# A change to a kernel

A Trainium2 kernel in raw Bass. Each change is traced through the code before it is run; then its result is given, and at the end why.

## The inputs

From the reference program:

~~~python
kernel_name = 'mk_macaron_d1_jaxref_r4_9efb2f'
~~~

The reference program's inputs, by name, type and shape:

~~~text
L0_attn_x: float32 [4, 512, 1024]
L0_attn_wq_a: float32 [384, 1024]
L0_attn_q_norm_w: float32 [384]
L0_attn_wq_b: float32 [6144, 384]
L0_attn_wkv_a: float32 [192, 1024]
L0_attn_kv_norm_w: float32 [128]
L0_attn_wkv_b: float32 [8192, 128]
L0_attn_wo: float32 [1024, 4096]
L0_ffn_router_w: float32 [8, 1024]
L0_ffn_router_b: float32 [8]
L0_ffn_A: float32 [8, 16, 1024]
L0_ffn_Bm: float32 [8, 1024, 16]
~~~

## The kernel

This version passes the check below. Parts that the changes do not touch are left out, as marked.

~~~python
from contextlib import ExitStack
import concourse.bass as bass
from concourse import mybir
ALU = mybir.AluOpType
ACT = mybir.ActivationFunctionType
F32 = mybir.dt.float32
F32R = mybir.dt.float32r
AX_X = mybir.AxisListType.X
P = 128
MASKED = -1.0e30
LN_EPS = 1e-5
RMS_EPS = 1e-6
def build_macaron(nc, x, wzkv, qnorm, kvnorm, wqn, wpe, wk, wv, wo, ra, rb, bm,
                  c_ident, c_mask, c_tri, c_tok, c_pos, kept_out, kept_q, out):
    TOK, D = x.shape
    SEQ = c_pos.shape[2]
    NPAIR = TOK // SEQ // 2
    NT = 2 * SEQ // P
    HT = NT // 2
    PAIR = 2 * SEQ
    KD = D // P
    NH, _, QL = wqn.shape
    KQ = QL // P
    L = wk.shape[2]
    RO = c_tok.shape[2]
    ZK = QL + L + RO
    NG = NH // 2
    E = rb.shape[0]
    R = (ra.shape[1] - E) // E
    ER = E * R
    RA = E + ER
    NS = SEQ // P
    HALF = 512
    QSCALE = float((P + RO) ** -0.5)
    FFN_SCALE = 0.5 * 8.0 / R
# ... lines 36 to 38 left out
    HQ = P // 2
    def keys_of(u, i):
        return max(P, HQ * (4 * u + i + 1))
    def blocks_of(u, i):
        return (4 * u + i) // 2 + 1
    def poff(u, i):
        return P * sum(blocks_of(u, n) for n in range(i))
    F0 = [0, NT, 3 * NT]
    NF = [NT, 2 * NT, NT]
    U0 = [0, 2 * NT, 5 * NT]
    LAT = [True, True, False]
    NPRE = 3
    def lat_pair(s):
        return s
    def slot_of(p, t):
        return (t + (NT - NPRE) * p) % NT
# ... lines 55 to 59 left out
    def target(s, i):
        if s == 1 and i >= NT:
            return slot_of(1, i - NT)
        return slot_of(1, i) if s == 2 else i
    with ExitStack() as ctx:
        def sb(name, shape, dt=F32):
            return ctx.enter_context(nc.sbuf_tensor(name, shape, dt))
        def sem(name):
            return ctx.enter_context(nc.semaphore(name))
# ... lines 69 to 121 left out
        NB = 3
# ... lines 123 to 157 left out
        def pre(t):
            return [xpre[:, :], pos_tab[:, :, :].rearrange("p a n -> p (a n)"), stage(S1 - D, D)][t]
        def x_of(s, i):
            src = source(s, i)
            return pre(src[1]) if isinstance(src, tuple) else xacc[:, src, :]
        ps = ctx.enter_context(nc.psum_tensor("ps", [P, 8, HALF], F32))
        ZH = ZK // 2
        def bx(u):
            even = u % 2 == 0 or any(U0[s] + NF[s] <= u < U0[s] + NF[s] + NT for s in range(3) if LAT[s])
            return (ps[:, 0:2, :] if even else ps[:, 3:5, :]).rearrange("p a b -> p (a b)")
        bh = ps[:, 2, 0:2 * RA]
        def bkk(n):
            return ps[:, 2 if n % NT < 5 else 6, 0:P]
        bzs = [ps[:, 3 + n, 0:ZH] for n in range(2)]
        def bout(f):
            return ps[:, 3:5, :] if f >= F0[2] + 2 and f % 2 == 0 else ps[:, 5:7, :]
        bhw = ps[:, 7, :]
        bt = ps[:, 7, :]
        def by_head(ap):
            return ap.rearrange("p (t h s) -> p h t s", h=2, s=HQ)
        def by_tile(ap):
            return ap.rearrange("p (t s) -> p t s", s=HQ)
        def bank_s(i):
            return ps[:, i % 2, :]
        def bank_t(i):
            return ps[:, 2 + i % 2, :]
        bank_pv = ps[:, 4, :]
        bank_q = ps[:, 5, :]
        def bank_y(j):
            return ps[:, 6 + j % 2, :]
        def bank_m(name, first):
            return bank_y({"m1": 0, "m3": 1}[name]) if first and name in ("m1", "m3") else bank_q
# ... lines 190 to 197 left out
        wl_in = [sem(f"wl_in{n}") for n in range(NB)]
        wl_hi = sem("wl_hi")
        wl_lo = sem("wl_lo")
        pool_chain = sem("pool_chain")
        h_read = sem("h_read")
# ... lines 203 to 207 left out
        bm_lo = sem("bm_lo")
        x_in = [sem(f"x_in{j}") for j in range(NT)]
        ln_chain = sem("ln_chain")
        xm_in = sem("xm_in")
        pre_chain = sem("pre_chain")
        ln_rstd = sem("ln_rstd")
        xn_ready = sem("xn_ready")
        xt_done = sem("xt_done")
        xt_hi = sem("xt_hi")
        xt_lo = sem("xt_lo")
        h_done = sem("h_done")
        gate_chain = sem("gate_chain")
        gate_exp = sem("gate_exp")
        hw_ready = sem("hw_ready")
        hwt_done = sem("hwt_done")
        hwt_hi = sem("hwt_hi")
        hwt_lo = sem("hwt_lo")
        ffn_done = sem("ffn_done")
        ffn_added = sem("ffn_added")
        half_done = sem("half_done")
        half_added = sem("half_added")
        stored = [sem(f"stored{t}") for t in range(NT)]
        zk_done = sem("zk_done")
        ssq_ready = sem("ssq_ready")
        rms_chain = sem("rms_chain")
        rms_ready = sem("rms_ready")
        tok_chain = sem("tok_chain")
        zck_ready = sem("zck_ready")
        zckt_done = sem("zckt_done")
        lat_hi = sem("lat_hi")
        lat_lo = sem("lat_lo")
        wq_in = sem("wq_in")
        wpe_in = sem("wpe_in")
        wq_kept = sem("wq_kept")
        wo_kept = sem("wo_kept")
        q_back = [sem(f"q_back{h}") for h in range(2)]
        o_back = [sem(f"o_back{n}") for n in range(2)]
        wo_in = sem("wo_in")
        wpe_hi = sem("wpe_hi")
        wpe_lo = sem("wpe_lo")
        scores_done = sem("scores_done")
        masked = sem("masked")
        max_ready = sem("max_ready")
        exp_done = sem("exp_done")
        rec_ready = sem("rec_ready")
        prob_ready = sem("prob_ready")
        pt_done = sem("pt_done")
        pt_hi = sem("pt_hi")
        pt_lo = sem("pt_lo")
        q_full = sem("q_full")
        q_act = sem("q_act")
        q_dve = sem("q_dve")
        swap_in = sem("swap_in")
        rope_chain = sem("rope_chain")
        rope_ready = sem("rope_ready")
        qst_in = sem("qst_in")
        pv_done = sem("pv_done")
        o_hi = sem("o_hi")
        o_lo = sem("o_lo")
        y_done = sem("y_done")
        y_added = sem("y_added")
        block = ctx.enter_context(nc.Block())
        GATE_STEPS = 11
        def mom_of(s, i):
            return mom_pre[:, i - NT] if taken_early(s, i) else mom[:, i % NT]
        def lat_at(s, i):
            if not LAT[s]:
                return []
            at = [{1: (0,), 2: (1, 2), 5: (3, 4), 6: (5, 6, 7)},
                  {5: (0,), 6: (1,), 7: (2,), 9: (3,), 10: (4,), 11: (5,), 13: (6,), 14: (7,)}][s]
            return [s * KD + k for k in at.get(i, ())]
        def mom_at(s, i):
            return [i + 4] if s == 0 and i + 4 < NF[0] else []
        def taken_early(s, i):
            return s == 1 and i >= NT
        def chain_n(u):
            return u - NT if u >= U0[1] + 2 * NT else u
        EARLY = list(reversed(range(NT)))
        def early_tile(g, k):
            n = (g - NG + 2) * 4 + k
            return n, EARLY[n]
        def first_lats(s, i):
            if not LAT[s]:
                return []
            return [{6: [0], 7: [1]}, {14: [0]}][s].get(i, [])
        def slot_n(p, g, k):
            return (p * NG + g) * 4 + k
        def settle(eng):
            eng.sem_inc(settled, 1)
        FILLS = [{
            "front":  [None, None, "m2", None],
            "output": [None, "q3", "m3", "w1"],
            "second": [None, "m0", "pe0", "q0"],
            "first":  ["pe1", None, None, None],
            "third":  ["q2", None, "w0", "q1"],
            "values": [None, "m1", None, None],
        }] + [{
            "second": [None, "q2", None, "q0"],
            "first":  ["pe1", None, "pe0", None],
            "third":  [None, "q3", None, "q1"],
        }] * (NPAIR - 1)
        FIRST = [["pf1", "q2", "m1", "q3", "m3", "m0", "m2", "pe0", "w0", "w1", "q0", "q1"]] \
            + [["pf1", "q2", "q3", "pe0", "q0", "q1"]] * (NPAIR - 1)
        def fill_at(p, place, k):
            return FILLS[p].get(place, [None] * 4)[k]
        def q_events(p, last, first=False):
            if first:
                return FIRST_EV[p]
            names = [row[k] for k in range(4) for row in FILLS[p].values() if row[k]]
            if last:
                names = [name for name in names if name not in ("w0", "w1", "pe0", "q0", "q1")]
            return counted(names, 0, 0)
        def counted(names, a, d):
            found = {}
            for name in names:
                found[name] = (a, d)
                a, d = a + 1, d + (name[0] != "p")
            return found
        BEFORE = [["pe0", "w0", "w1", "q0", "q1", "pe1"]] + [["pe0", "q0", "q1", "pe1"]] * (NPAIR - 1)
        PRO = [counted(names, -len(names), 2 - len(names)) for names in BEFORE]
        FIRST_EV = [counted(names, 0, 0) for names in FIRST]
        PART = SEQ // 2
        EV = [len(q_events(p, False)) for p in range(NPAIR)]
        EVD = [n - 2 for n in EV]
        def qbase(p, g):
            return sum(EV[:p]) * NG + p + EV[p] * g + len(BEFORE[p])
        def qbase_d(p, g):
            return sum(EVD[:p]) * NG + EVD[p] * g + len(BEFORE[p]) - 2
        def turns(p, g, b):
            first = isinstance(g, int) and g == 0
            return p * (2 * NG + 1) + 2 * g + b + 1 + (not first)
        def rotated_columns(p, name, ev):
            if name == "pf1":
                return PART, SEQ
            return 0, PART if name == "pe1" and ev is PRO[p] else SEQ
        def q_slot(p, g, b, first, last):
            if first and b == 0:
# ... lines 345 to 351 left out
        def weights_filled(last, first, half):
            ev = q_events(0, last, first)
            a, d = max(ev[name] for name in (("m2", "m3") if half else ("m0", "m1")))
            return a + 1, d + 1
        def y_slot(k, j):
            b, t0 = [(1, 0), (1, 2), (0, 0), (0, 2)][k]
            return b, t0 + j % 2, j // 2
        def y_n(p, g, k):
            return p * 16 * NG + 16 * g + 4 * k - 8
        def y_final(p, t):
            return y_n(p, NG - 1, t // 2 + 2) + 3 + t % 2
        def all_slots(p):
            return slot_n(p, NG, 0)
        def all_y(p):
            return y_n(p, NG, 1) + 4
        def all_q(p):
            return qbase(p, NG - 1) + len(q_events(p, True))
# ... lines 369 to 374 left out
        def _(sp):
            def load_ra():
                sp.dma_start(s_ra, ra.rearrange("(k p) n -> p k n", p=P)).then_inc(ra_in, 16)
            def load_bm():
                sp.dma_start(s_bm, bm).then_inc(bm_in, 16)
            def load_x(s, i):
                t = i if s == 0 else NT + i - NT
                sp.dma_start(x_of(s, i), xt[s * NT + (i if s == 0 else i - NT)]).then_inc(x_in[t % NT], 16)
            def load_lat(n):
                used = n - NB + 1 if n % KD >= NB else n // KD * KD
                if used:
                    sp.wait_ge(wl_hi, used)
                    sp.wait_ge(wl_lo, used)
                buf = n % KD % NB
                sp.dma_start(s_lat[:, buf, :], wzkv_k[:, n % KD, :]).then_inc(wl_in[buf], 16)
# ... lines 390 to 400 left out
            def load_wo(g):
                sp.dma_start(s_wv, wv[bass.ds(2 * g, 2)].rearrange("h p n -> p h n")).then_inc(wo_in, 16)
                sp.dma_start(s_wo, wo[bass.ds(2 * g, 2)].rearrange("h p n -> p h n")).then_inc(wo_in, 16)
# ... lines 404 to 517 left out
            def attention(p):
                sp.wait_ge(wl_hi, (p + 1) * KD)
                sp.wait_ge(wl_lo, (p + 1) * KD)
                load_wq(p, 0)
                sp.wait_ge(q_act, qbase(p, 0) + PRO[p]["pe0"][0] + 1)
                swap_halves()
                sp.wait_ge(zk_done, (p + 1) * NT - 1)
                stack_halves(turns(p, 0, 0), 0, None)
                first_body(p)
                with sp.Fori(1, NG - 1 - (p == 0)) as g:
                    body(p, g)
                if p == 0:
                    body(p, NG - 2, early=True)
                body(p, NG - 1, last=True, early=p == 0)
            def store(s, i):
                sp.wait_ge(ffn_added, F0[s] + i + 1)
                sp.dma_start(outt[(s - 1) * NT + i], xacc[:, target(s, i), :]).then_inc(stored[i], 16)
# ... lines 535 to 590 left out
            sp.wait_ge(ffn_added, F0[2] + NT)
            sp.dma_start(outt[2 * NT - 1, :, HALF:D], xacc[:, target(2, NT - 1), HALF:D]).then_inc(stored[NT - 1], 16)
            for t in range(NT - 1):
                sp.wait_ge(stored[t], 32)
            sp.wait_ge(stored[NT - 1], 48)
        @block.tensor
        def _(pe):
            def products(dst, passes, start=True, stop=True, skip=False):
                for n, (w, m) in enumerate(passes):
                    last = nc.tensor.matmul(dst, w, m, start=start and n == 0,
                                            stop=stop and n == len(passes) - 1, skip_group_check=skip)
                return last
            def three(w_hi, w_lo, m_hi_, m_lo_):
                return [(w_hi, m_hi_), (w_hi, m_lo_), (w_lo, m_hi_)]
            def turn_x(u, left):
                pe.wait_ge(xn_ready, u + 1)
                if left:
                    pe.wait_ge(xt_hi, left)
                    pe.wait_ge(xt_lo, left)
                for k in range(KD):
                    last = nc.tensor.transpose(bx(u)[:, k * P:(k + 1) * P], xn[u % 2][:, k * P:(k + 1) * P], ident[:, :])
                last.then_inc(xt_done, 1)
            def ffn_up(f, u, k0=0, k1=KD):
                if k0 == 0:
                    pe.wait_ge(xt_hi, u + 1)
                    pe.wait_ge(xt_lo, u + 1)
                    if f:
                        pe.wait_ge(h_read, f)
                b = u % 2
                for k in range(k0, k1):
                    ks = slice(k * P, (k + 1) * P)
                    nc.tensor.matmul(bh, xnT[:, b, 0, ks], w_ra[:, k].rearrange("p a r -> p (a r)"),
                                     start=(k == 0), stop=False, skip_group_check=True)
                    last = nc.tensor.matmul(bh[:, 0:RA], xnT[:, b, 1, ks], w_ra[:, k, 0, :],
                                            start=False, stop=(k == KD - 1), skip_group_check=True)
                if k1 == KD:
                    last.then_inc(h_done, 1)
            def turn_h(c):
                pe.wait_ge(hw_ready, c + 1)
                if c:
                    pe.wait_ge(hwt_hi, c)
                    pe.wait_ge(hwt_lo, c)
                for t in range(HT):
                    last = nc.tensor.transpose(bhw[:, t * P:(t + 1) * P], hw[:, t, :], ident[:, :])
                last.then_inc(hwt_done, 1)
            def ffn_down(f):
                if f % HT == 0:
                    pe.wait_ge(hwt_hi, f // HT + 1)
                    pe.wait_ge(hwt_lo, f // HT + 1)
                before = f - 1 if f >= F0[2] + 3 else 0 if f == F0[2] + 2 else f
                if before:
                    pe.wait_ge(ffn_added, before)
                t = f % HT
                hT = [hwT[:, part, t * P:(t + 1) * P] for part in range(2)]
                for n in range(2):
                    s = slice(n * HALF, (n + 1) * HALF)
                    last = products(bout(f)[:, n, :], three(hT[0], hT[1], w_bm[:, 0, s], w_bm[:, 1, s]))
                    if f == F0[2] + NF[2] - 1 and n == 0:
                        last.then_inc(half_done, 1)
                last.then_inc(ffn_done, 1)
            def latents(n, u, k0, k1):
                if k0 == 0:
                    pe.wait_ge(xt_hi, u + 1)
                    pe.wait_ge(xt_lo, u + 1)
                    if n:
                        pe.wait_ge(z_read, 2 * n)
                b = u % 2
                for k in range(k0, k1):
                    for c, (xp, wp) in enumerate(((0, 0), (0, 1), (1, 0))):
                        for half in range(2):
                            last = nc.tensor.matmul(bzs[half], xnT[:, b, xp, k * P:(k + 1) * P],
                                                    w_lat[:, wp, k, half * ZH:(half + 1) * ZH],
                                                    start=(k == 0 and c == 0), stop=(k == KD - 1 and c == 2))
                if k1 == KD:
                    last.then_inc(zk_done, 1)
            def turn_latents(n):
                pe.wait_ge(zck_ready, n + 1)
                if n:
                    pe.wait_ge(lat_hi, 4 * n)
                    pe.wait_ge(lat_lo, 4 * n)
                for c in range(4):
                    nc.tensor.transpose(bt[:, c * P:(c + 1) * P], zck[:, c * P:(c + 1) * P], ident[:, :])
                nc.tensor.transpose(bkk(n), zck[:, 4 * P:5 * P], ident[:, :]).then_inc(zckt_done, 1)
            def ffn_step(s, i):
                f, u = F0[s] + i, U0[s] + i
                if s == 0 and i == NF[0] - 1:
                    ffn_up(f, u, 0, 4)
                    ffn_down(f - 6)
                    ffn_up(f, u, 4, KD)
                    ffn_down(f - 5)
                    turn_x(u + 1, u)
                    ffn_down(f - 4)
                    return
                if s and i >= 6 and i % HT == 2:
                    ffn_up(f, u, 0, 6)
                    ffn_down(f - 6)
                    ffn_up(f, u, 6, KD)
                else:
                    ffn_up(f, u)
                if i + 2 < NF[s]:
                    turn_ffn(s, i + 2)
                if i >= 5 and i % HT == 1:
                    if s and i == 5:
                        pe.wait_ge(y_added, all_y(s - 1))
                    turn_h(f // HT - 1)
                if i == 5:
                    pe.wait_ge(bm_hi, s + 1)
                    pe.wait_ge(bm_lo, s + 1)
                    return
                if s == 0:
                    if i == 6:
                        ffn_down(f - 6)
                elif i % HT != 1:
                    ffn_down(f - 5)
                if i == NF[s] - 1 and LAT[s]:
                    turn_x(u + 1, u)
                if i == NF[s] - 1:
                    ffn_down(f - 4)
            def turn_ffn(s, i):
                turn_x(U0[s] + i, U0[s] + i - 1 if i > 1 else 0)
            def rest_of_ffn(s, j):
                if j == 0:
                    turn_h((F0[s] + NF[s]) // HT - 1)
                else:
                    ffn_down(F0[s] + NF[s] - 5 + j)
            def lat_step(s, j):
                p = lat_pair(s)
                n, u = p * NT + j, U0[s] + NF[s] + j
                if j == 0:
                    pe.wait_ge(wl_hi, (p + 1) * KD)
                    pe.wait_ge(wl_lo, (p + 1) * KD)
                    pe.wait_ge(h_read, F0[s] + NF[s])
                latents(n, u, 0, 4)
                if j + 1 < NT:
                    turn_x(u + 1, u + 1)
                latents(n, u, 4, 6)
                if j == NT - 3:
                    pe.wait_ge(lat_hi, 4 * (p * NT + HT))
                    pe.wait_ge(lat_lo, 4 * (p * NT + HT))
                    pe.wait_ge(ffn_added, F0[s] + NF[s])
                    fill(p, 0, "pe0", PRO[p])
                if j == NT - 2 and p == 0:
                    fill(p, 0, "w0", PRO[p])
                latents(n, u, 6, KD)
                if j == NT - 2 and p == 0:
                    fill(p, 0, "w1", PRO[p])
                if j < 5:
                    rest_of_ffn(s, j)
                if j == 1:
                    pe.wait_ge(hwt_hi, (F0[s] + NF[s]) // HT)
                    pe.wait_ge(hwt_lo, (F0[s] + NF[s]) // HT)
                if j:
                    turn_latents(n - 1)
            def first_body(s):
                p = lat_pair(s)
                n, u = p * NT + NT - 1, U0[s] + NF[s] + NT - 1
                ev = q_events(p, False, True)
                def score(k, i):
                    scores(p, 0, k, i, True, False)
                def turn(k, i):
                    turn_probs(slot_n(p, 0, k), k, i, k == 0)
                def fills(*names):
                    for name in names:
                        if name in ev:
                            fill(p, 0, name, ev)
                def outputs(k, *js):
                    for j in js:
                        output(p, 0, k, j, True, False)
                latents(n, u, 0, 2)
                fill(p, 0, "q0", PRO[p])
                latents(n, u, 2, 4)
                turn_latents(n - 1)
                fill(p, 0, "q1", PRO[p])
                latents(n, u, 4, 6)
                score(0, 0)
                score(0, 1)
                latents(n, u, 6, KD)
                score(0, 2)
                score(0, 3)
                fill(p, 0, "pe1", PRO[p])
                score(1, 0)
                score(1, 1)
                score(1, 2)
                turn_latents(n)
                turn(0, 0)
                pe.wait_ge(z_read, 2 * (n + 1))
                turn(0, 1)
                score(1, 3)
                turn(0, 2)
                turn(0, 3)
                pe.wait_ge(lat_hi, 4 * (n + 1))
                pe.wait_ge(lat_lo, 4 * (n + 1))
                fills("pf1")
                values(slot_n(p, 0, 0), 0, True)
                fills("q2")
                turn(1, 0)
                turn(1, 1)
                fills("m1")
                turn(1, 2)
# ... lines 790 to 943 left out
            def fills(p, g, k, place, ev):
                name = fill_at(p, place, k)
                if name in ev:
                    fill(p, g, name, ev)
# ... lines 948 to 969 left out
            def body(p, g, last=False):
                for k in range(4):
                    slot(p, g, k, last)
            def drained(p, s):
                n = all_slots(p) - 1
                def out_(k, j):
                    output(p, NG, k, j, False, False)
                def up(i):
                    ffn_up(F0[s] + i, U0[s] + i)
# ... lines 979 to 1005 left out
            def attention(p):
                first_body(p)
                with pe.Fori(1, NG - 1) as g:
                    body(p, g)
                body(p, NG - 1, last=True)
                drained(p, p + 1)
            def lat_steps(s):
                for j in range(NT - 1):
                    lat_step(s, j)
            def keep_clock(count, bank):
                for _ in range(count):
                    nc.tensor.matmul(bank[:, 0:P], ident[:, :], ident[:, :], start=True, stop=True)
# ... lines 1018 to 1042 left out
        def _(act):
            def hi(dst, src):
                return nc.scalar.activation(dst, src, ACT.Copy)
            def split_ra(n):
                act.wait_ge(ra_in, 16 * (n + 1))
                hi(w_ra[:, :, 0, :], s_ra).then_inc(ra_hi, 1)
            def split_bm(n):
                act.wait_ge(bm_in, 16 * (n + 1))
                hi(w_bm[:, 0], s_bm).then_inc(bm_hi, 1)
            def normalise(u, src, m):
# ... lines 1053 to 1055 left out
                nc.scalar.activation(xn[u % 2], src, ACT.Identity, bias=m[:, 3:4], scale=m[:, 2:3]).then_inc(xn_ready, 1)
            def norm_ffn(s, i):
                if taken_early(s, i) and i > NT:
                    act.wait_ge(x_in[i - NT], 32)
                normalise(U0[s] + i, x_of(s, i), mom_of(s, i))
            def norm_lat(s, j):
                normalise(U0[s] + NF[s] + j, xacc[:, slot_of(lat_pair(s), j), :], mom[:, j])
            def turned_x(u):
                act.wait_ge(xt_done, u + 1)
                hi(xnT[:, u % 2, 0, :], bx(u)).then_inc(xt_hi, 1)
            def turned_ffn(s, i):
                if i >= 2:
                    act.wait_ge(h_done, F0[s] + i - 1)
                turned_x(U0[s] + i)
            def turned_lat(s, j):
                if j >= 2:
                    act.wait_ge(zk_done, lat_pair(s) * NT + j - 1)
                else:
                    act.wait_ge(h_done, F0[s] + NF[s] + j - 1)
                turned_x(U0[s] + NF[s] + j)
            def keep_h(f):
                act.wait_ge(h_done, f + 1)
                if f >= 2:
                    act.wait_ge(h_added, f - 1)
                hi(h_parts[f % 2], bh).then_inc(h_read, 1)
            def lat_weights(n):
                buf = n % KD % NB
                before = len(range(buf, KD, NB)) * (n // KD) + n % KD // NB
                act.wait_ge(wl_in[buf], 16 * (before + 1))
                hi(w_lat[:, 0, n % KD, :], s_lat[:, buf, :]).then_inc(wl_hi, 1)
            def gates(c):
                act.wait_ge(gate_chain, c * GATE_STEPS + 3)
                ts = slice((c % 2) * HT, (c % 2 + 1) * HT)
                nc.scalar.activation(lgt[:, 1, ts], lgt[:, 0, ts], ACT.Exp).then_inc(gate_exp, 1)
            def turned_h(c):
                act.wait_ge(hwt_done, c + 1)
                if c:
                    act.wait_ge(ffn_done, HT * c)
                hi(hwT[:, 0, :], bhw).then_inc(hwt_hi, 1)
            def keep_latents(n):
                act.wait_ge(zk_done, n + 1)
                if n:
                    act.wait_ge(zck_ready, n)
                for half in range(2):
                    hi(zr[:, half * ZH:(half + 1) * ZH], bzs[half]).then_inc(z_read, 1)
            def squares(n):
                if n:
                    act.wait_ge(rms_ready, n)
                act.wait_ge(z_read, 2 * n + 2)
                if n % NT == 0:
                    act.wait_ge(h_added, F0[n // NT] + NF[n // NT])
                nc.scalar.activation(junk[:, 0:QL], zr[:, 0:QL], ACT.Square, scale=float(QL ** -0.5),
                                     accum_out=ssq[:, 0, 0:1]).then_inc(ssq_ready, 1)
                act.wait_ge(ssq_ready, 2 * n + 1)
                nc.scalar.activation(junk[:, 0:L], zr[:, QL:QL + L], ACT.Square, scale=float(L ** -0.5),
                                     accum_out=ssq[:, 0, 1:2]).then_inc(ssq_ready, 1)
            def latents(n):
                t = n % NT
                act.wait_ge(zckt_done, n + 1)
                ts = slice(t * P, (t + 1) * P)
                hi(lat[:, 0, t, :], zck[:, QL:QL + L]).then_inc(lat_hi, 1)
                hi(zT[:, 0, :, ts], bt[:, 0:QL].rearrange("p (k t) -> p k t", k=KQ)).then_inc(lat_hi, 1)
                hi(keyT[:, 0, ts], bt[:, QL:QL + P]).then_inc(lat_hi, 1)
                hi(ropeT[:, 0, ts], bkk(n)).then_inc(lat_hi, 1)
            def ffn_step(s, i):
                c = (F0[s] + i) // HT
                if s == 1 and i == NF[s] - 1:
                    norm_lat(s, 0)
                keep_h(F0[s] + i)
                if i + 2 < NF[s]:
                    turned_ffn(s, i + 2)
                if i >= 5 and i % HT == 1:
                    turned_h(c - 1)
                if s == 0 and i == NF[s] - 1:
                    norm_lat(s, 0)
                if i % HT == 3:
                    gates(c)
                if LAT[s] and i == NF[s] - 1:
                    turned_lat(s, 0)
                if i == 0:
                    split_bm(s)
                if i + 3 < NF[s]:
                    norm_ffn(s, i + 3)
                if LAT[s] and i == NF[s] - 1:
                    norm_lat(s, 1)
                if s == 1 and i == 5:
                    act.wait_ge(y_done, all_y(0))
                for n in lat_at(s, i):
                    lat_weights(n)
            def lat_step(s, j):
                p = lat_pair(s)
                n = p * NT + j
                if j:
                    keep_latents(n - 1)
                    squares(n - 1)
                if j == 1:
                    turned_h((F0[s] + NF[s]) // HT - 1)
                if j > 1:
                    latents(n - 2)
                if j + 2 < NT:
                    norm_lat(s, j + 2)
                if j == 2:
                    split_wpe(p, 0)
                if j + 1 < NT:
                    turned_lat(s, j + 1)
                if j == NT - 3:
                    read_fill(p, 0, "pe0", PRO[p])
                    if p > 0:
                        q_weights_back(0, 0)
                        q_weights_back(0, 1)
                if j == NT - 2 and p == 0:
                    read_fill(p, 0, "w0", PRO[p])
                    read_fill(p, 0, "w1", PRO[p])
            def first_body(s):
                p = lat_pair(s)
                n = p * NT + NT - 1
                ev = q_events(p, False, True)
                def turn(k, i):
                    turned(slot_n(p, 0, k), k, i)
                def fills(*names):
                    for name in names:
                        if name in ev:
                            read_fill(p, 0, name, ev, True)
                keep_latents(n - 1)
                squares(n - 1)
                latents(n - 2)
                read_fill(p, 0, "q0", PRO[p])
                latents(n - 1)
                read_fill(p, 0, "q1", PRO[p])
                exps(p, 0, 0, 0)
                exps(p, 0, 0, 1)
                keep_latents(n)
                squares(n)
                exps(p, 0, 0, 2)
                exps(p, 0, 0, 3)
                read_fill(p, 0, "pe1", PRO[p])
                exps(p, 0, 1, 0)
                exps(p, 0, 1, 1)
                turn(0, 0)
                turn(0, 1)
                latents(n)
                turn(0, 2)
                turn(0, 3)
                fills("pf1")
                exps(p, 0, 1, 2)
                exps(p, 0, 1, 3)
                valued(slot_n(p, 0, 0), 0)
                fills("q2")
                turn(1, 0)
                turn(1, 1)
                fills("m1")
# ... lines 1207 to 1237 left out
            def q_weights_back(g, h):
                act.dma_start(w_q[:, h].bitcast(F32), kept_q[bass.ds(g, 1), :, h].rearrange("a p s n -> p (a s) n"))\
                   .then_inc(q_back[h], 16)
            def out_weights(p, g, half):
                act.wait_ge(y_done, y_n(p, g, 1) + 2 * half + 2)
                settle(act)
                out_weights_back(act, g, half)
# ... lines 1245 to 1264 left out
                        act.wait_ge(wq_kept, 16 * (g + 1))
                    dst, src = w_q[:, int(name[1]), 0, :], bank_q[:, 0:QL]
                hi(dst, src).then_inc(q_act, 1)
            def exps(p, g, k, i):
                n = slot_n(p, g, k)
                act.wait_ge(max_ready, 4 * n + i + 1)
                u = k % 2
                w = keys_of(u, i)
                nc.scalar.activation(prob[u][:, poff(u, i):poff(u, i) + w], bank_s(i)[:, 0:w], ACT.Exp,
                                     bias=negmax[:, k % 2, i:i + 1],
                                     accum_out=rowsum[:, k % 2, i:i + 1]).then_inc(exp_done, 1)
            def turned(n, k, i):
                count = blocks_of(k % 2, i)
                act.wait_ge(pt_done, 4 * n + i + 1)
                hi(pT[:, 0, 0:count, i * P:(i + 1) * P],
                   bank_t(i)[:, 0:count * P].rearrange("p (j s) -> p j s", s=P)).then_inc(pt_hi, 1)
            def valued(n, k):
                act.wait_ge(pv_done, n + 1)
                hi(oT[:, k % 2, 0].rearrange("p h (t s) -> p h t s", s=HQ), by_head(bank_pv)).then_inc(o_hi, 1)
            def split_wpe(p, g):
                act.wait_ge(wpe_in, 16 * (p * NG + g + 1))
                hi(w_pe[:, 0, :], s_wpe.rearrange("p k n -> p (k n)")).then_inc(wpe_hi, 1)
            def body(p, g, last=False):
                ev = q_events(p, last)
                def fills(k, place):
                    name = fill_at(p, place, k)
                    if name in ev:
                        read_fill(p, g, name, ev)
                for k in range(4):
                    n, before = slot_n(p, g, k) - 1, (k - 1) % 4
                    fills(k, "front")
                    exps(p, g, k, 0)
                    exps(p, g, k, 1)
                    turned(n, before, 0)
                    turned(n, before, 1)
                    fills(k, "output")
                    turned(n, before, 2)
                    exps(p, g, k, 2)
                    fills(k, "second")
                    if k == 1 and p > 0:
                        out_weights(p, g, 0)
                    turned(n, before, 3)
                    exps(p, g, k, 3)
                    fills(k, "first")
                    if k == 1 and not last:
                        split_wpe(p, g + 1)
                    fills(k, "third")
                    if k == 1 and p > 0 and not last:
                        q_weights_back(g + 1, 0)
                        q_weights_back(g + 1, 1)
                    valued(n, before)
                    fills(k, "values")
                    if k == 1 and p > 0:
                        out_weights(p, g, 1)
            def drained(p, s):
                n = all_slots(p) - 1
                for i in range(NS):
                    turned(n, 3, i)
                norm_ffn(s, 0)
                act.wait_ge(qst_in, 64 * (p + 1) * (2 * NG + 1))
                split_ra(s)
                valued(n, 3)
                norm_ffn(s, 1)
                turned_ffn(s, 0)
                turned_ffn(s, 1)
                norm_ffn(s, 2)
                for i in range(5):
                    keep_h(F0[s] + i)
                    turned_ffn(s, i + 2)
                    if i == 3:
                        gates((F0[s] + i) // HT)
                    norm_ffn(s, i + 3)
                    if i == 0:
                        split_bm(s)
            def attention(p):
                first_body(p)
                with act.Fori(1, NG - 1) as g:
                    body(p, g)
                body(p, NG - 1, last=True)
                drained(p, p + 1)
            def lat_steps(s):
                for j in range(NT - 1):
                    lat_step(s, j)
            split_ra(0)
            norm_ffn(0, 0)
            turned_ffn(0, 0)
            norm_ffn(0, 1)
            norm_ffn(0, 2)
            turned_ffn(0, 1)
            for i in range(NF[0]):
                ffn_step(0, i)
            lat_steps(0)
            attention(0)
            for i in range(5, NF[1]):
                ffn_step(1, i)
            lat_steps(1)
            attention(1)
            for i in range(5, NF[2]):
                ffn_step(2, i)
            turned_h((F0[2] + NF[2]) // HT - 1)
        @block.vector
        def _(dve):
            def lo(dst, src, part):
                return nc.vector.tensor_tensor(dst, src, part.bitcast(F32), ALU.subtract)
            def split_ra(n):
                dve.wait_ge(ra_hi, n + 1)
                lo(w_ra[:, :, 1, :], s_ra, w_ra[:, :, 0, :]).then_inc(ra_lo, 1)
            def moments(n, xs, m, chain):
                st = stats[:, n % 2]
                for half in range(2):
                    nc.vector.bn_stats(st[:, half, :], xs[:, half * HALF:(half + 1) * HALF]).then_inc(chain, 1)
                dve.wait_ge(chain, 3 * n + 2)
                nc.vector.bn_aggr(m[:, 0:2], st).then_inc(chain, 1)
            def mom_ffn(s, i):
                if s == 0:
                    dve.wait_ge(x_in[i], 16)
                else:
                    dve.wait_ge(y_added, y_final(s - 1, i))
                moments(chain_n(U0[s] + i), x_of(s, i), mom[:, i], ln_chain)
            def mom_early(g, k):
                n, t = early_tile(g, k)
                dve.wait_ge(xm_in, 16 * (n + 1))
                moments(n, xpre[:, :], mom_pre[:, t], pre_chain)
            def mom_lat(s, j):
                dve.wait_ge(ffn_added, F0[s] + NF[s] - NT + j + 1)
                moments(chain_n(U0[s] + NF[s] + j), xacc[:, slot_of(lat_pair(s), j), :], mom[:, j], ln_chain)
            def turned_x(u):
                dve.wait_ge(xt_hi, u + 1)
                lo(xnT[:, u % 2, 1, :], bx(u), xnT[:, u % 2, 0, :]).then_inc(xt_lo, 1)
            def gates(c, stage_):
                first = (0, 3, 7, GATE_STEPS)
                step = [first[stage_]]
                base = c * GATE_STEPS
                def link(ins):
                    step[0] += 1
                    ins.then_inc(gate_chain, 1)
                    dve.wait_ge(gate_chain, base + step[0])
                V = nc.vector
                ts = slice((c % 2) * HT, (c % 2 + 1) * HT)
                logit, ex, gate = (lgt[:, i, ts] for i in range(3))
                top, total, scale = (gsc[:, i, ts] for i in range(3))
                def per_tile(ap):
                    return ap.rearrange("p (t a) -> p t a", a=1).to_broadcast([P, HT, E])
                if stage_ == 0:
                    dve.wait_ge(h_added, (c + 1) * HT)
                    link(V.tensor_tensor(logit, hb[:, ts, 0:E],
                                         rb_bc[:, :].rearrange("p (a e) -> p a e", a=1).to_broadcast([P, HT, E]),
                                         ALU.add))
                    link(V.tensor_reduce(top, logit, AX_X, ALU.max))
                    link(V.tensor_tensor(logit, logit, per_tile(top), ALU.subtract))
                if stage_ == 1:
                    dve.wait_ge(gate_exp, c + 1)
                    mine = ex.rearrange("p t (e a) -> p t e a", a=1).to_broadcast([P, HT, E, E])
                    other = ex.rearrange("p t (a e) -> p t a e", a=1).to_broadcast([P, HT, E, E])
                    before = tri[:, :, :].rearrange("p (a e) f -> p a e f", a=1).to_broadcast([P, HT, E, E])
                    link(V.tensor_tensor(cmp[:, 0], other, mine, ALU.is_gt))
                    link(V.tensor_tensor(cmp[:, 1], other, mine, ALU.is_ge))
                    link(V.copy_predicated(cmp[:, 0], before.bitcast(mybir.dt.uint32), cmp[:, 1]))
                    link(V.tensor_reduce(rank[:, ts], cmp[:, 0], AX_X, ALU.add))
                if stage_ == 2:
                    link(V.scalar_tensor_tensor(gate, rank[:, ts], 1.5, ex, ALU.is_lt, ALU.mult))
                    link(V.tensor_reduce(total, gate, AX_X, ALU.add))
                    link(V.reciprocal(scale, total))
                    link(V.scalar_tensor_tensor(gate, gate, FFN_SCALE, per_tile(scale), ALU.mult, ALU.mult))
                    if c:
                        dve.wait_ge(hwt_done, c)
                    w = gate.rearrange("p t (e a) -> p t e a", a=1).to_broadcast([P, HT, E, R])
                    V.tensor_tensor(hw[:, :].rearrange("p t (e r) -> p t e r", r=R),
                                    hb[:, ts, E:RA].rearrange("p t (e r) -> p t e r", r=R), w,
                                    ALU.mult).then_inc(hw_ready, 1)
                assert step[0] == first[stage_ + 1]
            def turned_h(c):
                dve.wait_ge(hwt_hi, c + 1)
                lo(hwT[:, 1, :], bhw, hwT[:, 0, :]).then_inc(hwt_lo, 1)
# ... lines 1439 to 1452 left out
            def tokens(n):
                t = n % NS
                V = nc.vector
# ... lines 1456 to 1458 left out
                H = RO // 2
# ... lines 1460 to 1474 left out
            def latents(n):
                t = n % NT
                ts = slice(t * P, (t + 1) * P)
                dve.wait_ge(lat_hi, 4 * n + 1)
                lo(lat[:, 1, t, :], zck[:, QL:QL + L], lat[:, 0, t, :]).then_inc(lat_lo, 1)
                dve.wait_ge(lat_hi, 4 * n + 3)
                lo(zT[:, 1, :, ts], bt[:, 0:QL].rearrange("p (k t) -> p k t", k=KQ), zT[:, 0, :, ts]).then_inc(lat_lo, 1)
                lo(keyT[:, 1, ts], bt[:, QL:QL + P], keyT[:, 0, ts]).then_inc(lat_lo, 1)
                dve.wait_ge(lat_hi, 4 * n + 4)
                lo(ropeT[:, 1, ts], bkk(n), ropeT[:, 0, ts]).then_inc(lat_lo, 1)
# ... lines 1485 to 1518 left out
            def lat_step(s, j):
                p = lat_pair(s)
                n = p * NT + j
                c = (F0[s] + NF[s]) // HT - 1
                if j == 0:
                    gates(c, 1)
                    gates(c, 2)
                if j == 1:
                    turned_h(c)
                if j > 1:
                    latents(n - 2)
                if j:
                    tokens(n - 1)
                if j + 1 < NT:
                    turned_x(U0[s] + NF[s] + j + 1)
                if 1 <= j < 5:
                    ffn_add(s, NF[s] + j - 5)
                if j < 5:
                    mom_lat(s, j + 3)
                if s == 0 and j == 0:
                    dve.wait_ge(consts_in, 16 * 8)
                    nc.vector.tensor_scalar(qn_bc[:, :], qn_bc[:, :], QSCALE, None, ALU.mult).then_inc(vec_const, 1)
                    dve.wait_ge(vec_const, 1)
                if j == NT - 2 and p == 0:
                    read_fill(p, 0, "w0", PRO[p])
                    read_fill(p, 0, "w1", PRO[p])
                if j == NT - 2:
                    for u in range(2):
                        for i in range(NS):
                            a, b = poff(u, i) + keys_of(u, i), poff(u, i + 1)
                            if a < b:
                                nc.vector.memset(prob[u][:, a:b], 0.0)
# ... lines 1551 to 1554 left out
                def maxi(k, i):
                    maxima(p, 0, k, i)
                def turn(k, i):
                    pt_split(slot_n(p, 0, k), k, i)
                def fills(*names):
                    for name in names:
                        if name in ev:
                            read_fill(p, 0, name, ev)
                def adds(k, *js):
                    for j in js:
                        y_add(p, 0, k, j)
# ... lines 1566 to 1682 left out
            def o_split(n, k):
                dve.wait_ge(o_hi, n + 1)
                high, low = (oT[:, k % 2, part].rearrange("p h (t s) -> p h t s", s=HQ) for part in range(2))
                lo(low, by_head(bank_pv), high).then_inc(o_lo, 1)
# ... lines 1687 to 1715 left out
            def body(p, g, last=False, early=False):
                for k in range(4):
                    slot(p, g, k, last, early)
# ... lines 1719 to 1721 left out
                def y(k, *js):
                    for j in js:
                        y_add(p, NG, k, j)
# ... lines 1725 to 1756 left out
            def attention(p):
                first_body(p)
                with dve.Fori(1, NG - 1 - (p == 0)) as g:
                    body(p, g)
                if p == 0:
                    body(p, NG - 2, early=True)
                body(p, NG - 1, last=True, early=p == 0)
                drained(p, p + 1)
            def lat_steps(s):
                for j in range(NT - 1):
                    lat_step(s, j)
# ... lines 1768 to 1779 left out
                ffn_step(1, i)
            lat_steps(1)
            attention(1)
            for i in range(5, NF[2]):
                ffn_step(2, i)
            c = (F0[2] + NF[2]) // HT - 1
            gates(c, 1)
            gates(c, 2)
            ffn_add(2, NF[2] - 6)
            turned_h(c)
            for i in range(NF[2] - 5, NF[2]):
                ffn_add(2, i)
        @block.gpsimd
        def _(pool):
            G = nc.gpsimd
            def ln(u, moms, chain, count):
                def m(a):
                    return moms[:, a:a + 1]
                pool.wait_ge(chain, count)
                G.tensor_scalar_add(m(1), m(1), LN_EPS).then_inc(pool_chain, 1)
                pool.wait_ge(pool_chain, 3 * u + 1)
                G.tensor_tensor(m(2), m(1), neg_half[:, 0:1], ALU.pow).then_inc(pool_chain, 1)
                pool.wait_ge(pool_chain, 3 * u + 2)
                G.tensor_tensor(m(3), m(0), m(2), ALU.mult).then_inc(pool_chain, 1)
                pool.wait_ge(pool_chain, 3 * u + 3)
                G.tensor_scalar(m(3), m(3), -1.0, None, ALU.mult).then_inc(ln_rstd, 1)
            def ln_ffn(s, i):
                u = U0[s] + i
                if taken_early(s, i):
                    ln(u, mom_of(s, i), pre_chain, 3 * NT)
                else:
                    ln(u, mom_of(s, i), ln_chain, 3 * chain_n(u) + 3)
            def ln_lat(s, j):
                u = U0[s] + NF[s] + j
                ln(u, mom[:, j], ln_chain, 3 * chain_n(u) + 3)
            def lat_weights(n):
                pool.wait_ge(wl_hi, n + 1)
                G.tensor_tensor(w_lat[:, 1, n % KD, :], s_lat[:, n % KD % NB, :], w_lat[:, 0, n % KD, :].bitcast(F32),
                                ALU.subtract).then_inc(wl_lo, 1)
            def split_bm(n):
                pool.wait_ge(bm_hi, n + 1)
                G.tensor_tensor(w_bm[:, 1], s_bm, w_bm[:, 0].bitcast(F32), ALU.subtract).then_inc(bm_lo, 1)
            def add_h(f):
                pool.wait_ge(h_read, f + 1)
                if f >= NT:
                    pool.wait_ge(hw_ready, f // HT - 1)
                G.tensor_tensor(hb[:, f % NT, :], h_parts[f % 2][:, 0:RA], h_parts[f % 2][:, RA:2 * RA],
                                ALU.add).then_inc(h_added, 1)
            def rms_norm(n):
                pool.wait_ge(ssq_ready, 2 * n + 2)
                G.tensor_scalar_add(ssq[:, 1, :], ssq[:, 0, :], RMS_EPS).then_inc(rms_chain, 1)
                pool.wait_ge(rms_chain, n + 1)
                if n:
                    pool.wait_ge(zck_ready, n)
                G.tensor_tensor(rms[:, :], ssq[:, 1, :], neg_half[:, :], ALU.pow).then_inc(rms_ready, 1)
            def ffn_step(s, i):
                if s == 1 and i == NF[1] - 1:
                    ln_lat(s, 0)
                add_h(F0[s] + i)
                for n in mom_at(s, i):
                    ln_ffn(s, n)
                if taken_early(s, i + 4) and i + 4 < NF[s]:
                    ln_ffn(s, i + 4)
                if s == 1 and i == NF[1] - 1:
                    for j in range(1, 3):
                        ln_lat(s, j)
                if i == 0:
                    split_bm(s)
                for n in lat_at(s, i):
                    if s == 0 and n == KD - 1:
                        ln_lat(0, 0)
                    lat_weights(n)
                if s == 0 and i == NF[0] - 1:
                    ln_lat(0, 1)
                    ln_lat(0, 2)
            def lat_step(s, j):
                p = lat_pair(s)
                n = p * NT + j
                if j:
                    rms_norm(n - 1)
                if j == 2:
                    split_wpe(p, 0)
                if j < 5:
                    ln_lat(s, j + 3)
            def split_wpe(p, g):
                pool.wait_ge(wpe_hi, p * NG + g + 1)
                settle(pool)
                G.tensor_tensor(w_pe[:, 1, :], s_wpe.rearrange("p k n -> p (k n)"), w_pe[:, 0, :].bitcast(F32),
                                ALU.subtract).then_inc(wpe_lo, 1)
            def rotate(r, a_wait, first=False, between=None, c0=0, c1=SEQ):
                step = [4 * (r - 1)]
                def link(ins):
                    step[0] = step[0] + 1
                    ins.then_inc(rope_chain, 1)
                    pool.wait_ge(rope_chain, step[0])
                    settle(pool)
                raw, swapped, both = (rope_f[:, k, c0:c1] for k in range(3))
                high, low = (rope_r[:, k, c0:c1] for k in range(2))
                pool.wait_ge(q_act, a_wait)
                settle(pool)
                if not first:
                    pool.wait_ge(qst_in, 64 * (r - 1))
                    settle(pool)
                link(G.tensor_tensor(both, raw, pos_tab[:, 0, c0:c1], ALU.mult))
                if between is not None:
                    between()
                pool.wait_ge(swap_in, 64 * r)
                settle(pool)
                link(G.tensor_tensor(swapped, swapped, pos_tab[:, 1, c0:c1], ALU.mult))
                link(G.tensor_tensor(high, both, swapped, ALU.add))
                link(G.tensor_tensor(both, both, swapped, ALU.add))
                G.tensor_tensor(low, both, high.bitcast(F32), ALU.subtract).then_inc(rope_ready, 1)
            def body(p, g, first=False, last=False):
                ev = q_events(p, last, first)
                if first:
                    rotate(turns(p, 0, 1) + 1, qbase(p, 0) + ev["pf1"][0] + 1, c0=PART,
                           between=lambda: split_wpe(p, 1))
                else:
                    rotate(turns(p, g, 1), qbase(p, g) + ev["pe1"][0] + 1)
                if not last and not first:
                    split_wpe(p, g + 1)
                if not last:
                    rotate(turns(p, g, 1) + 1 + first, qbase(p, g) + ev["pe0"][0] + 1)
            def attention(p):
                body(p, 0, first=True)
                with pool.Fori(1, NG - 1) as g:
                    body(p, g)
                body(p, NG - 1, last=True)
            def lat_steps(s):
                p = lat_pair(s)
                for j in range(NT - 1):
                    if j == NT - 2:
                        pool.wait_ge(consts_in, 16 * (8 + p))
                        rotate(turns(p, 0, 0), qbase(p, 0) + PRO[p]["pe0"][0] + 1, first=True,
                               between=lambda: lat_step(s, NT - 2))
                    else:
                        lat_step(s, j)
                rms_norm(p * NT + NT - 2)
                rms_norm(p * NT + NT - 1)
                rotate(turns(p, 0, 1), qbase(p, 0) + PRO[p]["pe1"][0] + 1, c1=PART)
            def drained(s):
                for i in range(NT):
# ... lines 1922 to 1944 left out
def kernel(L0_attn_x, L0_attn_wq_a, L0_attn_q_norm_w, L0_attn_wq_b, L0_attn_wkv_a, L0_attn_kv_norm_w,
# ... lines 1946 to 1950 left out
    B, S, D = np.shape(L0_attn_x)
    QL = np.shape(L0_attn_wq_a)[0]
    L = np.shape(L0_attn_kv_norm_w)[0]
    RO = np.shape(L0_attn_wkv_a)[0] - L
    NOPE = 128
    NH = np.shape(L0_attn_wq_b)[0] // (NOPE + RO)
    E, R, _ = np.shape(L0_ffn_A)
# ... lines 1958 to 1990 left out
    for name, a in arrays.items():
        a = np.ascontiguousarray(a)
        feeds[f"in_{name}"] = a
        args.append(nc.dram_tensor(f"in_{name}", a.shape, mb.dt.from_np(a.dtype), kind="ExternalInput").ap())
    names = list(arrays)
    out = nc.dram_tensor("out_0", (B * S, D), mb.dt.float32, kind="ExternalOutput").ap()
    kept_out = nc.dram_tensor("kept_out", (NH // 2, 128, 2, 2, D), mb.dt.float32, kind="Internal").ap()
    kept_q = nc.dram_tensor("kept_q", (NH // 2, 128, 2, 2, QL), mb.dt.float32, kind="Internal").ap()
# ... lines 1999 to 2002 left out
~~~

## The check

Each version is built for the chip and then run in the instruction-level simulator with its race detector on. The run must end, and the outputs must be finite and agree with the reference within bounds. A version can fail by a data race, a semaphore race, a deadlock, NaN or inf, wrong values, a read of memory that it has not written, or a refusal by the build. The simulator fills memory that was never written with NaN and refuses most reads of bytes that still belong to an earlier tile. The race detector takes semaphore waits and drains, with what follows from them, as order. Queue order serves between TensorE's matmuls and transposes, except in the row-tile case below; on another engine it does not order a compute instruction's write after an earlier compute instruction's read, whatever the distance. It also counts as data races, when nothing orders them, two engines on one PSUM bank and 32-partition quadrant, reads included; two matmuls from different row tiles of one tiling mode into one bank and quadrant; and two Pool instructions in which different Q7 cores both read or both write the same 16 partitions, the cores being counted from each operand's start partition. A wait on an engine's compute instruction covers its earlier compute instructions. Most reads of SBUF or PSUM bytes last written under another tensor's name are refused, padding included.

## Change 1, to the kernel above

~~~diff
--- before.py
+++ after.py
@@ -273,7 +273,7 @@
         def lat_at(s, i):
             if not LAT[s]:
                 return []
-            at = [{1: (0,), 2: (1, 2), 5: (3, 4), 6: (5, 6, 7)},
+            at = [{2: (0,), 3: (1,), 4: (2,), 5: (3,), 6: (4, 5), 7: (6, 7)},
                   {5: (0,), 6: (1,), 7: (2,), 9: (3,), 10: (4,), 11: (5,), 13: (6,), 14: (7,)}][s]
             return [s * KD + k for k in at.get(i, ())]
         def mom_at(s, i):
@@ -1122,6 +1122,8 @@
                 if s == 1 and i == NF[s] - 1:
                     norm_lat(s, 0)
                 keep_h(F0[s] + i)
+                if i + 3 < NF[s]:
+                    norm_ffn(s, i + 3)
                 if i + 2 < NF[s]:
                     turned_ffn(s, i + 2)
                 if i >= 5 and i % HT == 1:
@@ -1134,8 +1136,6 @@
                     turned_lat(s, 0)
                 if i == 0:
                     split_bm(s)
-                if i + 3 < NF[s]:
-                    norm_ffn(s, i + 3)
                 if LAT[s] and i == NF[s] - 1:
                     norm_lat(s, 1)
                 if s == 1 and i == 5:
@@ -1330,10 +1330,10 @@
                 norm_ffn(s, 2)
                 for i in range(5):
                     keep_h(F0[s] + i)
+                    norm_ffn(s, i + 3)
                     turned_ffn(s, i + 2)
                     if i == 3:
                         gates((F0[s] + i) // HT)
-                    norm_ffn(s, i + 3)
                     if i == 0:
                         split_bm(s)
             def attention(p):
@@ -1846,7 +1846,7 @@
                 if i == 0:
                     split_bm(s)
                 for n in lat_at(s, i):
-                    if s == 0 and n == KD - 1:
+                    if s == 0 and n == KD - 3:
                         ln_lat(0, 0)
                     lat_weights(n)
                 if s == 0 and i == NF[0] - 1:
~~~

### Trace

1. Hunks in order.
- `lat_at`, s=0: weights 0..7 move from steps {1,2,5,6} to {2:0, 3:1, 4:2, 5:3, 6:4,5, 7:6,7}. It touches `s_lat`, `w_lat`, `wl_in`, `wl_hi` and `wl_lo`, on ACT and Pool alike.
- ACT `ffn_step`: `norm_ffn(s, i + 3)` moves ahead of `turned_ffn(s, i + 2)`. It touches `xn[u%2]`, `xn_ready` and `ln_rstd`.
- The old place of that norm, behind `split_bm`, is removed.
- ACT `drained`: the same move for i = 0..4.
- Pool `ffn_step`: `ln_lat(0, 0)` is issued before weight KD-3 instead of KD-1. It touches `mom`, `pool_chain` and `ln_rstd`.

2. Sizes. D is two bn_stats halves of 512, so D=1024 and KD=8. In `lat_step`, `if j < 5: ln_lat(s, j + 3)` joins the earlier ln_lat of 0, 1 and 2, so j reaches 7 and NT=8. Hence HT=4, NF=[8,16,8], U0=[0,16,40]. The last step of s=0 is i=7, with `U0[0]+NF[0]` = 8 for latent tile 0.

3. Does the earlier norm overwrite an `xn` slot not yet transposed? At i=2 it writes `xn[5%2]`, last used by u=3. PE issues `turn_x(3)` in step 1, behind `ffn_up(1)` and ahead of `ffn_up(2)`. ACT's `keep_h(2)` has met `h_done` >= 3. The Trainium skill says matmuls complete in program order, so the transpose of u=3 is over. At i=4 it writes u=7 over u=5, turned in step 3: the same ordering.

4. Does PE or ACT wait in a ring through that move? `turn_x(u+2)` needs `xn_ready` u+3, given by the norm one step earlier. The norm for i+3 needs Pool's ln of i+3, which for i=1..4 is issued in Pool step i-1 by `mom_at`, right after `add_h(i-1)` and ahead of that step's weights. Those Pool waits lead to `h_read` i, already given. The DVE side of these moments is in the left-out `ffn_step`, so it is not settled here.

5. `drained`: ACT norms tile i+3 after `keep_h`; transposes lag in the same way. The Pool and DVE parts are partly left out, and nothing printed contradicts the move.

6. Order of `ln_lat(0, 0)` in the Pool chain. `pool_chain` demands u order: `mom_at` gives u=4..7 in steps 0..3, then u=8 comes in step 6 between weights 4 and 5. `ln` waits `ln_chain` 27, from `mom_lat(0,0)`, which needs `ffn_added` 1. PE issues `ffn_down(0)` in step 6 after `ffn_up(6)`, needing only bm and hwT. No dependence on weight 5 is printed there, so this step closes as far as the lines go.

7. Buffer reuse under the new table. `load_lat(7)` waits `wl_hi` and `wl_lo` >= 5. ACT step 6 converts weights 4 and 5, and Pool step 6 subtracts weight 4 ahead of `ln_lat(0, 0)`. So the loads of 6 (needs 4) and 7 (needs 5) can proceed; loading is no obstacle.

8. Step 7 now holds weights 6 and 7. Does their place fit the lns of step 7?
Pool, i=7: `add_h(7)`, then `for n in lat_at(s, i)`: `lat_weights(6)` opens with `pool.wait_ge(wl_hi, n + 1)`, that is 7. `lat_weights(7)` waits 8. Only after the loop come `ln_lat(0, 1)` and `ln_lat(0, 2)`.
ACT, i=7: `keep_h(7)`, `norm_lat(0,0)`, `gates(1)`, `turned_lat(0,0)`, then `if LAT[s] and i == NF[s] - 1: norm_lat(s, 1)`, and only after that `for n in lat_at(s, i): lat_weights(n)`.

9. Values at that point. `wl_hi` has one increment per ACT `lat_weights`; weights 0..5 are done by step 6, so it stands at 6. Pool stands at 7. `norm_lat(0, 1)` normalises u=9 with `mom[:, 1]` columns 2 and 3, which only Pool's `ln_lat(0, 1)` computes; that ln signals `ln_rstd` as its tenth increment. Could another place supply it? Pool has issued u=0..8 only, so `ln_rstd` is at most 9. The wait itself lies in the left-out part of `normalise`, but `ln_rstd` is the completion signal of these columns and the cross-engine read needs it. With the wait, ACT waits for Pool's ln, Pool waits for `wl_hi` 7, and the increment is behind ACT's norm: a ring.

10. Was this ring absent before? The old table put 5, 6, 7 in step 6, so Pool's step 7 loop was empty and `ln_lat(0, 1)` followed `add_h(7)` directly. For s=1 the last step is 15, where the table has no key.

11. Forecast: the ring of step 9 is static and holds on every schedule, at i=7 of the first FFN. The reordered norms show no fault in the printed lines. The run is expected to stop with ACT and Pool waiting on each other.

Verdict before the run: it deadlocks (chance of passing: 3 in 100).

### Result

The version deadlocked.

~~~text
DeadlockException: Deadlock detected!
simulate(): machine quiescent with 22 timeline(s) still parked — deadlock:
  core 0 I-1005: parked on SemWait { wait: SyncWait { sync_type: semaphore, id: 111, ant_name: Some("wl_hi"), wait_mode: sem_ge_imm, wait_value: Some(8), wait_reg: None }, receive_overhead_ns: 12 }
  core 0 I-10205: parked on SemWait { wait: SyncWait { sync_type: semaphore, id: 111, ant_name: Some("wl_hi"), wait_mode: sem_ge_imm, wait_value: Some(7), wait_reg: None }, receive_overhead_ns: 35 }
  core 0 I-6264: parked on SemWait { wait: SyncWait { sync_type: semaphore, id: 132, ant_name: Some("ln_rstd"), wait_mode: sem_ge_imm, wait_value: Some(10), wait_reg: None }, receive_overhead_ns: 4 }
[cut]
~~~

## Trying a fix

Steps 8 and 9 found it: Pool's `lat_weights(6)` parks on `wl_hi` 7 while ACT's `norm_lat(0, 1)` parks on `ln_rstd` 10. The `wl_hi` 8 wait is downstream. Pool must issue the two latent lns ahead of step 7's weights; that keeps the new table.

~~~diff
--- before.py
+++ after.py
@@ -1846,11 +1846,11 @@
                 if i == 0:
                     split_bm(s)
+                if s == 0 and i == NF[0] - 1:
+                    ln_lat(0, 1)
+                    ln_lat(0, 2)
                 for n in lat_at(s, i):
                     if s == 0 and n == KD - 3:
                         ln_lat(0, 0)
                     lat_weights(n)
-                if s == 0 and i == NF[0] - 1:
-                    ln_lat(0, 1)
-                    ln_lat(0, 2)
             def lat_step(s, j):
                 p = lat_pair(s)
~~~

`ln_lat(0, 1)` again directly follows `add_h(7)`, so `ln_rstd` reaches 10 without weight 6, ACT passes `norm_lat(0, 1)` and raises `wl_hi` to 7 and 8. `ln_lat(0, 0)` stays in step 6, so `pool_chain` keeps its order of u. The moments for `ln_lat(0, 2)` need `ffn_added` 3, given by `ffn_down(2)` ahead of `turn_x(8, 8)`. The remaining risk is the moved norms of later FFNs against left-out loads and DVE steps. Chance of passing: 77 in 100.

The patched version passed the check.

The run confirms the cure, with the earlier norms kept; nothing was run on a chip. "Pool must issue the two latent lns" is false: `ln_lat(0, 1)` is enough, as ACT reaches `norm_lat(s, j + 2)` behind weights 6 and 7. Moving `ln_lat(0, 2)` too holds both subtractions behind its moments. `ffn_down(2)` raises `ffn_done`, not `ffn_added` 3; that the add follows rests on left-out lines. The transpose that PE issues behind `ffn_down(2)` is `turn_x(8, 7)`, not `turn_x(8, 8)`: the call is `turn_x(u + 1, u)` with u=7.

## Why change 1 failed

The deciding rule comes from the code: each queue issues its own instructions in order, and the only increment that each wait needs stands behind the other wait. Before the change Pool had no weight in the last step of the first FFN, so only `add_h(7)` stood ahead of `ln_lat(0, 1)` there. A chip would hang too: the Trainium skill's page on debugging hangs names an unsatisfiable set of semaphore waits as a cause.

The trace in hindsight. The forecast was right. Steps 8 and 9 decided it by comparing the two engines' order at i=7. Step 9 inferred the `ln_rstd` wait from the left-out part of `normalise`; the message settles that. Steps 4 and 5 left the DVE side and `drained` open. The patched version keeps the earlier norm in `ffn_step` and in `drained` and passes, so the check finds no fault in that move.

To carry over. When a table that two engines share moves work into another step, compare both engines' order in and around that step: check that neither engine's wait stands before an increment that the other engine needs in order to reach the increment that meets this wait.
